# A change to a kernel

A Trainium2 kernel in raw Bass for eight cores. Each change is traced through the code before it is run; then its result is given, and at the end why.

## The inputs

The reference program's inputs, by name, type and shape, before any split over the cores:

~~~text
L0_attn_x: float32 [2, 1024, 128]
L0_attn_W_qkv: float32 [128, 384]
L0_attn_b_qkv: float32 [384]
L0_attn_W_proj: float32 [128, 128]
L0_attn_b_proj: float32 [128]
L0_ffn_gate_w: float32 [128, 16]
L0_ffn_gate_b: float32 [16]
L0_ffn_shared_wg: float32 [128, 64]
L0_ffn_shared_wu: float32 [128, 64]
L0_ffn_shared_wd: float32 [64, 128]
L0_ffn_experts_wg: float32 [16, 128, 64]
L0_ffn_experts_wu: float32 [16, 128, 64]
L0_ffn_experts_wd: float32 [16, 64, 128]
~~~

## The kernel

This version passes the check below. Parts that the changes do not touch are left out, as marked.

~~~python
from contextlib import ExitStack
import numpy as np
from concourse import mybir
F32 = mybir.dt.float32
F32R = mybir.dt.float32r
BF16 = mybir.dt.bfloat16
ALU = mybir.AluOpType
ACT = mybir.ActivationFunctionType
AX_X = mybir.AxisListType.X
CORES = 8
P = 128
B, T, C = 2, 1024, 128
H = 16
DH = C // H
E = 16
I = 64
NCH = E // 2
N = NCH + 1
EPS = 1e-5
SHARING = CORES // B
OWN = T // SHARING
NT = T // P
NI = OWN // P
SLAB = 512
NS = T // SLAB
TPS = SLAB // P
BANK = 512
GH = 4
NG = H // GH
JW = 32
VW = 16
DV = DH + 1
VT = H * VW + JW - VW
COPIES = 4
STAGED = 2
FIXED = COPIES - 1
KEYS = T + OWN
RAW = T + SLAB
AGAIN = SLAB
SEL = 96
SCALE = float(DH) ** -0.5
def slopes():
    start = 2.0 ** (-(2.0 ** -(np.log2(H) - 3)))
    return np.array([start * start ** i for i in range(H)], np.float32)
def two_parts(a):
    a = np.asarray(a, np.float64)
    m, e = np.frexp(a)
    high = np.ldexp(np.round(m * 4096) / 4096, e)
    return [high.astype(np.float32), (a - high).astype(np.float32)]
def order_of(core):
    r = core % SHARING
    own = np.arange(r * OWN, (r + 1) * OWN)
    return np.concatenate([own.reshape(NI, P)[::-1].reshape(-1), np.setdiff1d(np.arange(T), own)])
def key_columns(core):
    pos = order_of(core)
    at = np.concatenate([pos[:SLAB], pos[:OWN], pos[SLAB:]])
    block = np.full(KEYS, NI - 1)
    block[AGAIN:AGAIN + OWN] = 0
    return at, block
def key_column(p, s, i):
    if p == 1:
        return AGAIN + OWN + s * P
    return (AGAIN if s < NI and i == 0 else 0) + s * P
def positions(core):
    sl = slopes().astype(np.float64)
    pos = order_of(core)
    first = pos[:OWN].min()
    at, block = key_columns(core)
# ... lines 69 to 78 left out
        q_all[:, :, :, 2 + n, FIXED] = part
    for n, part in enumerate(two_parts(-sl * since[:, :, None])):
        q_all[:, :, :, 4 + n, FIXED] = part
    return {"q_all": q_all.reshape(P, -1), "k_fixed": k_fixed.reshape(GH * DH, RAW)}
def tables():
    bf = mybir.dt.np(BF16)
    sl = slopes().astype(np.float64)
    d = np.abs(np.arange(P)[:, None] - np.arange(P)[None, :])
    table = -0.5 * sl[None, :, None] * d[:, None, :]
    sel = np.zeros((SEL, NCH, 2, I), bf)
    for e in range(E):
        sel[[e, E + e, 2 * E + e], e // 2, e % 2, :] = 0.5
    return {
        "identity_bf": np.eye(P).astype(bf),
        "select": sel.reshape(SEL, NCH * P),
        "decay": table.reshape(P, -1).astype(np.float32),
        "decay_exp": np.exp(table).reshape(P, -1).astype(np.float32),
    }
EARLY = {"identity": P, "gate_w": E, "gate_b": E}
LATE = {"w_q": C, "w_k": C, "w_v": C, "w_proj": C, "b_q": C, "b_k": 1, "b_v": 1, "b_proj": C}
GU = P + NCH * 2 * P
GU_FIRST, GU_SECOND = P + 2 * P, P + 4 * 2 * P
A_, B_, SHARED_, DOWN_, C_ = range(5)
def lay_out(w):
    early = {"identity": np.eye(P, dtype=np.float32), "gate_w": w["gate_w"], "gate_b": np.tile(w["gate_b"], (P, 1))}
    late = {
        "w_q": w["W_qkv"][:, :C], "w_k": w["W_qkv"][:, C:2 * C], "w_v": w["W_qkv"][:, 2 * C:], "w_proj": w["W_proj"],
        "b_q": np.tile(w["b_qkv"][:C], (P, 1)), "b_k": w["b_qkv"][C:2 * C].reshape(C, 1),
        "b_v": w["b_qkv"][2 * C:].reshape(C, 1), "b_proj": np.tile(w["b_proj"], (P, 1)),
    }
    def chunks(a):
        return a.reshape(NCH, 2, C, I).transpose(2, 0, 1, 3).reshape(C, NCH, P)
    experts = np.stack([chunks(w["experts_wg"]), chunks(w["experts_wu"])], axis=2).reshape(C, NCH * 2 * P)
    return {
        "early": np.concatenate([early[k] for k in EARLY], axis=1),
        "late": np.concatenate([late[k] for k in LATE], axis=1),
        "gate_up": np.concatenate([w["shared_wg"], w["shared_wu"], experts], axis=1),
        "down": np.ascontiguousarray(w["experts_wd"].reshape(NCH, P, C).transpose(1, 0, 2)).reshape(P, NCH * C),
        "shared_down": w["shared_wd"],
    }
def by_partition(tokens):
    return tokens.reshape(-1, P, C).transpose(1, 0, 2).reshape(P, -1)
def columns(array, widths):
    views, at = [], 0
    for width in widths.values():
        views.append(array[:, at:at + width])
        at += width
    return views
def chunk_of(e, ns):
    return e // NCH * N + e % NCH + 1
PARTS2 = ((0, 0), (1, 0), (0, 1))
LINKS = 5
DOWN_LAG = 2
DEPTH2 = 4
RING = 4
HID = 3
SLABS_TILES = GH * NI
PAIR = 2
UNITS = GH * TPS // PAIR
LEAD = 18
TURN_AT = {0: 6, 1: 5, 2: 2, 3: 2}
TURN_LATER = 3
THIRD = 2 * UNITS
SIXTH = 6 * UNITS
ACT_SUMS = 5
SLOTS = 4
DECAYS = 2
LAST = NS * NG
def build_program(nc, d, x_in, x_out):
    with ExitStack() as ctx:
        def sem(name):
            return ctx.enter_context(nc.semaphore(name))
        def sb(name, cols, dt=F32):
            return ctx.enter_context(nc.sbuf_tensor(name, [P, cols], dt))[:, :]
# ... lines 153 to 155 left out
        early, late = sb("early", sum(EARLY.values())), sb("late", sum(LATE.values()))
        ident, gate_w, gate_b = columns(early, EARLY)
        w_q, w_k, w_v, w_proj, b_q, b_k, b_v, b_proj = columns(late, LATE)
        ident_bf = sb("identity_bf", P, BF16)
        select = sb("select", NCH * P, BF16)
        w_gu = [sb(f"w_gate_up_{k}", GU, F32R) for k in ("high", "low")]
        w_dn = [sb(f"w_down_{k}", (NCH + 1) * C, F32R) for k in ("high", "low")]
        w_gate = sb("w_route_parts", 2 * E, F32R)
        half_power = sb("half_power", NT)
# ... lines 165 to 181 left out
        hid_parts = [[sb(f"hidden_{k}{c}", SLAB, F32R) for c in range(RING)] for k in ("high", "low")]
        out_sb = sb("out_sum", SLAB)
# ... lines 184 to 212 left out
        ps = ctx.enter_context(nc.psum_tensor("psum", [P, 8 * BANK], F32))
        bank = [ps[:, b * BANK:(b + 1) * BANK] for b in range(8)]
        gate_ps, up_ps, wt_ps, aux_ps, shared_ps, out_ps = bank[0:2], bank[2:4], bank[4], bank[5], bank[6], bank[7]
        score_ps, acc_ps = bank[2:4], bank[4][:, 0:OWN]
        mx_ps, yt_ps = bank[6][:, 0:OWN], bank[6][:, OWN:2 * OWN]
        def mx_of(G):
            return mx_ps if G > 0 else acc_ps
        def tile_of(b):
            return bank[(0, 1, 7)[b % 3]]
        def score_of(u):
            if u >= SIXTH:
                return bank[(1, 7, 0, 3, 5, 2)[(u - SIXTH) % 6]]
            return bank[(2, 3)[u % 2]] if u < THIRD else bank[(5, 2, 3)[(u - THIRD) % 3]]
        def score_before(u):
            if u >= SIXTH:
                return u - 6
            return u - 2 if u < THIRD else u - 3
        def logits_of(F, s):
            return (wt_ps, aux_ps)[s][:, 0:F.tps * 2 * E].rearrange("p (n k e) -> p n k e", n=F.tps, k=2)
# ... lines 232 to 242 left out
            def __init__(self, nth, nth_low, tile, tiles, bank_, turned, turned_low, loaded=None):
                self.nth, self.nth_low, self.tile, self.tiles, self.loaded = nth, nth_low, tile, tiles, loaded
                cols = slice(tiles.start * P, tiles.stop * P)
                self.ps = bank_[:, 0:len(tiles) * P]
                self.turned = turned[:, cols]
                self.low = None if turned_low is None else turned_low[:, cols]
        stats_s, var_s, eps_s, rstd_s, xn_s, xn_ps_s, xt_s, xt_low_s = (
            sem(f"norm_{k}") for k in ("stats", "var", "eps", "rstd", "xn", "turned", "xt", "xt_low"))
        class Ffn:
            def __init__(self, name, ns, width, norms):
                self.ns, self.width, self.norms, self.tps = ns, width, norms, width // P
                self.tiles = [slice(s * self.tps, (s + 1) * self.tps) for s in range(ns)]
                self.cols = [slice(s * width, (s + 1) * width) for s in range(ns)]
                (self.logits_s, self.z_s, self.tanh_s, self.link_s, self.chosen_s, self.split_s, self.parts_s,
                 self.wt_ps_s, self.wt_s, self.gate_s, self.silu_s, self.up_s, self.gated_s, self.w_s, self.hid_s,
                 self.high_s, self.low_s, self.down_s, self.sum_s, self.turned_s, self.half_s, self.x_s) = (
                    sem(f"{name}_{k}") for k in (
                        "logits", "z", "tanh", "link", "chosen", "split", "parts", "wt_psum", "wt", "gate", "silu",
                        "up", "gated", "weights", "hidden", "hidden_high", "hidden_low", "down", "sum", "turned",
                        "half", "x_new"))
        def tiles_of(s):
            return range(s * TPS, (s + 1) * TPS)
# ... lines 265 to 267 left out
        ffn1, ffn2 = Ffn("ffn1", NS, SLAB, norm1), Ffn("ffn2", 1, OWN, [norm3])
# ... lines 269 to 285 left out
        store_s = sem("store")
        def piece(raw, w, at, size, rows=P):
            return raw, w[0][0:rows, at:at + size], w[1][0:rows, at:at + size]
        PIECES = [piece(raw_gu[:, 0:GU_FIRST], w_gu, 0, GU_FIRST),
# ... lines 290 to 292 left out
        def rows_of_head(j):
            return slice(j * JW, (j + 1) * JW)
        def exps_of(w):
            return PAIR * (w + 1)
        def gate_of(F, e):
            return gate_ps[e % 2] if F is ffn1 else bank[e % DEPTH2][:, 0:OWN]
        def up_of(F, e):
            return up_ps[e % 2] if F is ffn1 else bank[e % DEPTH2][:, OWN:2 * OWN]
        def weights_of(F, e):
            return wt_ps if F is ffn1 else (wt_ps, aux_ps)[e % 2][:, 0:OWN]
        def rows_of(c):
            return slice(0, I) if c == 0 else slice(0, P)
        def weights_low(eng, n):
            raw, high, low = PIECES[n]
            eng.wait_ge(high_s[n], 1)
            eng.tensor_tensor(low, raw, high.bitcast(F32), ALU.subtract).then_inc(low_s[n], 1)
        def split_weights(eng, F, s):
            t = F.tiles[s]
            w, p, r = wts[:, t], wts_parts[:, t], sig[:, t, 0:E]
            eng.wait_ge(F.chosen_s, s + 1)
            scale = inv[:, t].unsqueeze(2).to_broadcast([P, F.tps, E])
            eng.tensor_tensor(p[:, :, 0], w, scale, ALU.mult)
            eng.tensor_tensor(r, w, scale, ALU.mult).then_inc(F.split_s, 1)
            eng.wait_ge(F.split_s, 2 * s + 1)
            eng.tensor_tensor(p[:, :, 1], r, p[:, :, 0], ALU.subtract)
            eng.tensor_tensor(w, r, p[:, :, 0], ALU.subtract).then_inc(F.split_s, 1)
            eng.wait_ge(F.split_s, 2 * s + 2)
            eng.tensor_tensor(p[:, :, 2], w, p[:, :, 1], ALU.subtract).then_inc(F.parts_s, 1)
        def split_hidden(eng, F, n, done):
            rows = rows_of(n % N)
            eng.wait_ge(F.high_s, n + 1)
            eng.tensor_tensor(hid_parts[1][n % RING][rows, 0:F.width], hid[n % HID][rows, 0:F.width],
                              hid_parts[0][n % RING][rows, 0:F.width].bitcast(F32), ALU.subtract).then_inc(done, 1)
        with nc.Block() as block:
            @block.sync
            def _(sp):
                def load_decay(g):
                    at = g % DECAYS * GH
                    sp.dma_start(decay[:, at:at + GH, 2 * P:3 * P],
                                 d["decay"].rearrange("p (h t) -> p h t", h=H)[:, g * GH:(g + 1) * GH]
                                 ).then_inc(decay_s[g % DECAYS], 16)
                def load_rows(s, g, copy, part):
                    times = 2 if s == 0 else 1
                    rows = raw_rows[copy::COPIES, g % STAGED, s * T:s * T + times * SLAB]
                    source = k_parts[part][g * JW:(g + 1) * JW].unsqueeze(1).to_broadcast([JW, times, SLAB])
                    sp.dma_start(rows.rearrange("p (n t) -> p n t", n=times), source).then_inc(rows_s[s][g], 16)
                def load_group(s, g):
                    if g >= STAGED:
                        sp.wait_ge(rows_done_s[s], g - STAGED + 1)
                    for copy in range(FIXED):
                        part = 0 if copy < 2 else 1
                        sp.wait_ge((k_high_s, k_low_s)[part], s + 1)
                        load_rows(s, g, copy, part)
                sp.dma_start(x[:, 0:TPS], x_in[:, 0:TPS]).then_inc(x_in_s[0], 16)
                sp.dma_start(raw_gu[:, 0:GU_FIRST], d["gate_up"][:, 0:GU_FIRST]).then_inc(raw_s[A_], 16)
                sp.dma_start(raw_gu[:, GU_FIRST:GU_SECOND],
                             d["gate_up"][:, GU_FIRST:GU_SECOND]).then_inc(raw_s[B_], 16)
                sp.dma_start(x[:, TPS:], x_in[:, TPS:]).then_inc(x_in_s[1], 16)
                sp.dma_start(ident_bf, d["identity_bf"]).then_inc(ident_bf_s, 16)
                sp.dma_start(select[0:SEL], d["select"]).then_inc(select_s, 16)
                sp.dma_start(raw_sd, d["shared_down"]).then_inc(raw_s[SHARED_], 16)
                sp.dma_start(raw_dn, d["down"]).then_inc(raw_s[DOWN_], 16)
                sp.dma_start(raw_gu[:, GU_SECOND:], d["gate_up"][:, GU_SECOND:]).then_inc(raw_s[C_], 16)
                sp.dma_start(late, d["late"]).then_inc(late_s, 16)
                sp.dma_start(q_all, d["q_all"]).then_inc(rows_init_s, 16)
                sp.dma_start(raw_rows[FIXED::COPIES],
                             d["k_fixed"].unsqueeze(1).to_broadcast([GH * DH, STAGED, RAW])).then_inc(rows_init_s, 16)
                sp.dma_start(decay_exp, d["decay_exp"].rearrange("p (h t) -> p h t", h=H)).then_inc(decay_exp_s, 16)
                sp.wait_ge(zeros_s, 4)
                for g in range(DECAYS):
                    load_decay(g)
                for g in range(NG):
                    load_group(0, g)
                for g in range(DECAYS):
                    sp.wait_ge(tile_free_s, (g + 1) * SLABS_TILES)
                    load_decay(g + DECAYS)
                for g in range(NG):
                    load_group(1, g)
                sp.wait_ge(ffn2.x_s, 1)
                sp.dma_start(x_out, x[:, 0:NI]).then_inc(store_s, 16)
                sp.wait_ge(store_s, 16)
            @block.gpsimd
            def _(pool):
                def inverse_deviation(L):
                    t = slice(L.tiles.start, L.tiles.stop)
                    pool.wait_ge(eps_s, L.nth + 1)
                    pool.tensor_tensor(rstd[:, t], var_eps[:, t], half_power[:, t], ALU.pow).then_inc(rstd_s, 1)
                def minus_mean(L):
                    t = slice(L.tiles.start, L.tiles.stop)
                    pool.wait_ge(rstd_s, L.nth + 1)
                    pool.tensor_tensor(shift[:, t], negated[:, t], rstd[:, t], ALU.mult).then_inc(shift_s, 1)
                def split_query():
                    q = q_all.rearrange("p (t c) -> p t c", c=COPIES)
                    pool.wait_ge(q_full_s, 1)
                    pool.wait_ge(rows_init_s, 32)
                    pool.tensor_copy(q[:, :, 0:3:2].bitcast(F32R),
                                     q_full.unsqueeze(2).to_broadcast([P, OWN, 2])).then_inc(q_high_s, 1)
                    pool.wait_ge(q_high_s, 1)
                    pool.tensor_tensor(q[:, :, 1], q_full, q[:, :, 0], ALU.subtract).then_inc(q_low_s, 1)
                def round_rows(s, g):
                    cols = slice(0, SLAB + OWN) if s == 0 else slice(SLAB + OWN, KEYS)
                    size = cols.stop - cols.start
                    pool.wait_ge(rows_init_s, 32)
                    pool.wait_ge(rows_s[s][g], 16 * FIXED)
                    pool.tensor_copy(k_rows[:, g, cols],
                                     raw_rows[:, g % STAGED, s * T:s * T + size]).then_inc(rows_done_s[s], 1)
                def heads_of(g, done, before):
                    for j in range(GH):
                        rows = rows_of_head(j)
                        pool.wait_ge(done, before + j)
                        pool.tensor_copy(q_heads[rows, g, j], q_turned[rows, g]).then_inc(done, 1)
                def plain_heads():
                    pool.wait_ge(q_copied_s, 1)
                    heads_of(1, q_heads_s, 0)
                    pool.wait_ge(q_heads_s, GH)
                def heads_less_top(G):
                    pool.wait_ge(top_copied_s, G + 1)
                    heads_of(G % NG, top_rows_s, G * GH)
                    pool.wait_ge(top_rows_s, (G + 1) * GH)
                def split_maxima(G):
                    p, g = divmod(G, NG)
                    if p == 0:
                        pool.wait_ge(tile_free_s, (G + 1) * SLABS_TILES)
                    else:
                        pool.wait_ge(merged_s, G - NG + 1)
                    heads = q_blocks[:, :, g].rearrange("p i (j r) -> p i j r", j=GH)
                    high, low = heads[:, :, :, FIXED], heads[:, :, :, COPIES + FIXED]
                    tops = top[:, G * SLABS_TILES:(G + 1) * SLABS_TILES].rearrange("p (j i) -> p i j", j=GH)
                    pool.tensor_copy(high.bitcast(F32R), tops).then_inc(top_link_s, 1)
                    pool.wait_ge(top_link_s, G + 1)
                    pool.tensor_tensor(low, tops, high, ALU.subtract).then_inc(top_parts_s, 1)
                def own_tile(g, s):
                    w = g * TPS + s
                    pool.wait_ge(exp_s, exps_of(w))
                    block_ = probs[:, w % SLOTS, :, s * P:(s + 1) * P]
                    pool.tensor_tensor(block_, block_, decay_exp[:, g * GH:(g + 1) * GH], ALU.mult).then_inc(decayed_s, 1)
                def delta(g):
                    b0, b1 = (slice(n * SLABS_TILES, (n + 1) * SLABS_TILES) for n in (g, NG + g))
                    pool.wait_ge(merged_s, g + 1)
                    pool.tensor_tensor(factor[:, b0], top[:, b0], top[:, b1], ALU.subtract).then_inc(delta_s, 1)
                def zeros(n):
                    quarter = DECAYS * GH * (P + SLAB) // 4
                    pool.memset(decay_all[:, n * quarter:(n + 1) * quarter], 0.0).then_inc(zeros_s, 1)
                def scale_first(g):
                    pool.wait_ge(factor_s, g + 1)
                    pool.wait_ge(y_read_s, g + 1)
                    f = factor[:, g * SLABS_TILES:(g + 1) * SLABS_TILES].rearrange("p (j i) -> p i j", j=GH)
                    pool.tensor_tensor(y_first[:, g], y_first[:, g], f.unsqueeze(3).to_broadcast([P, NI, GH, DV]),
                                       ALU.mult).then_inc(scaled_s, 1)
# ... lines 442 to 490 left out
                for G in range(LAST):
                    p, g = divmod(G, NG)
                    if G >= 2 and G + 1 < LAST:
                        split_maxima(G + 1)
                    if G == 2:
# ... lines 496 to 512 left out
                    if p == 1:
                        scale_first(g)
                    if G + 1 >= NG and G + 1 < LAST:
                        delta(G + 1 - NG)
                inverse_deviation(norm3)
                for n in range(N - 1):
                    split_hidden(pool, ffn2, n, ffn2.low_s)
            @block.scalar
            def _(act):
                def weights_high(n):
                    raw, high, _ = PIECES[n]
                    act.wait_ge(raw_s[n], 16)
                    act.activation(high, raw, ACT.Copy).then_inc(high_s[n], 1)
                def turned(L):
                    act.wait_ge(xn_ps_s, L.nth + 1)
                    act.activation(L.turned, L.ps, ACT.Copy).then_inc(xt_s, 1)
                def normalise(L, k):
                    act.wait_ge(shift_s, L.nth)
                    for n in L.tiles[k:k + 1]:
                        act.activation(x_n[:, n], x[:, n], ACT.Identity, bias=shift[:, n:n + 1],
                                       scale=rstd[:, n:n + 1]).then_inc(xn_s, 1)
                def tanh(F, s):
                    act.wait_ge(F.z_s, s + 1)
                    act.activation(wts[:, F.tiles[s]], wts[:, F.tiles[s]], ACT.Tanh, scale=0.5).then_inc(F.tanh_s, 1)
                def weights_out(F, s):
                    act.wait_ge(F.wt_ps_s, s + 1)
                    act.wait_ge(wt_zero_s, 1)
                    act.activation(wT[0:3 * E, F.cols[s]],
                                   aux_ps[0:3 * E].bitcast(BF16)[:, F.cols[s]], ACT.Copy).then_inc(F.wt_s, 1)
                def silu_of(F, n):
                    s, c = divmod(n, N)
                    rows = rows_of(c)
                    gate = shared_ps[rows, 0:F.width] if c == 0 else gate_of(F, n - s - 1)
                    if F is ffn2 and c > 0:
                        act.wait_ge(F.up_s, n)
                    else:
                        act.wait_ge(F.gate_s, n + 1)
                    if n >= HID:
                        act.wait_ge(F.hid_s, n - HID + 1)
                    act.activation(silu[n % HID][rows, 0:F.width], gate, ACT.Silu).then_inc(F.silu_s, 1)
                def hidden_high(F, n):
                    rows = rows_of(n % N)
                    if n >= RING:
                        act.wait_ge(F.down_s, n - RING + 1)
                    act.wait_ge(F.hid_s, n + 1)
                    act.activation(hid_parts[0][n % RING][rows, 0:F.width], hid[n % HID][rows, 0:F.width],
                                   ACT.Copy).then_inc(F.high_s, 1)
                def sum_out(F, s):
                    act.wait_ge(F.down_s, (s + 1) * N)
                    if s > 0:
                        act.wait_ge(F.turned_s, s)
                    act.activation(out_sb[:, 0:F.width], out_ps[:, 0:F.width], ACT.Copy).then_inc(F.sum_s, 1)
                def keys_high(s):
                    act.wait_ge(k_ps_s, s + 1)
                    if s > 0:
                        for g in range(NG):
                            act.wait_ge(rows_s[0][g], 16 * FIXED)
                    act.activation(k_parts[0].bitcast(F32R), aux_ps, ACT.Identity, bias=b_k).then_inc(k_high_s, 1)
                def first_heads():
                    act.wait_ge(q_zeros_s, NG)
                    act.wait_ge(q_turned_s, 1)
                    for j in range(2):
                        rows = rows_of_head(j)
                        act.activation(q_heads[rows, 0, j], score_ps[0][rows, 0:OWN], ACT.Copy).then_inc(first_act_s, 1)
                def query_out():
                    act.wait_ge(first_dve_s, 2)
                    act.activation(q_turned[:, 1], score_ps[0][:, OWN:2 * OWN], ACT.Copy).then_inc(q_copied_s, 1)
                def later_heads(g):
                    act.wait_ge(q_turned_s, 2)
                    for j in range(GH):
                        rows = rows_of_head(j)
                        act.activation(q_heads[rows, g, j], score_ps[1][rows, (g - 2) * OWN:(g - 1) * OWN],
                                       ACT.Copy).then_inc(later_heads_s, 1)
                def values(s):
                    act.wait_ge(v_s, s + 1)
                    act.wait_ge(v_ones_s, 1)
                    act.activation(v_heads[:, s * TPS:(s + 1) * TPS, :, 0:DH],
                                   aux_ps.rearrange("p (t h k) -> p t h k", t=TPS, h=H), ACT.Copy).then_inc(v_done_s, 1)
                def maxima(G):
                    act.wait_ge(top_turned_s, G + 1)
                    if G == 1:
                        act.wait_ge(q_heads_s, GH)
                    elif G >= NG:
                        act.wait_ge(top_rows_s, (G - NG + 1) * GH)
                    act.activation(q_turned[:, G % NG], mx_of(G), ACT.Copy).then_inc(top_copied_s, 1)
                def exp(u):
                    w, pair = divmod(u, PAIR)
                    if w >= SLOTS:
                        act.wait_ge(pv_s, w - SLOTS + 1)
                    act.wait_ge(score_s, u + 1)
                    act.activation(probs[:, w % SLOTS, 2 * pair:2 * pair + 2],
                                   score_of(u).rearrange("p (j t) -> p j t", j=2), ACT.Exp).then_inc(exp_s, 1)
                def sums(G):
                    act.wait_ge(pv_s, (G + 1) * TPS)
                    if G >= 2:
                        act.wait_ge(y_turned_s, G - 1)
                    act.activation(y_sb[:, G % 2], acc_ps, ACT.Copy).then_inc(y_s, 1)
                def factors(g):
                    act.wait_ge(delta_s, g + 1)
                    b = slice(g * SLABS_TILES, (g + 1) * SLABS_TILES)
                    act.activation(factor[:, b], factor[:, b], ACT.Exp).then_inc(factor_s, 1)
# ... lines 614 to 630 left out
                for n in range(NS * N):
# ... lines 632 to 641 left out
                    if n == 10:
                        sum_out(ffn1, 0)
                    if n == 12:
                        for k in range(TPS):
# ... lines 646 to 652 left out
                query_out()
                sum_out(ffn1, 1)
                later_heads(2)
                values(0)
# ... lines 657 to 659 left out
                for G in range(LAST):
                    for k in range(UNITS):
# ... lines 662 to 668 left out
                            keys_high(1)
                        if u == 10:
                            values(1)
                        if k == 4 and 0 < G <= ACT_SUMS:
                            sums(G - 1)
                        if k == TURN_AT.get(G, TURN_LATER) and G + 1 < LAST:
                            maxima(G + 1)
                        if k == 1 and G >= NG:
                            factors(G - NG)
                act.activation(small[:, 1:2], small[:, 0:1], ACT.Silu)
                act.wait_ge(proj_turned_s, 1)
                act.activation(yT, gate_ps[0][:, 0:OWN], ACT.Identity, bias=b_v).then_inc(proj_yt_s, 1)
                turned(norm3)
                tanh(ffn2, 0)
                for n in range(HID):
                    silu_of(ffn2, n)
                weights_out(ffn2, 0)
                for n in range(N):
                    if n > 0 and n + 2 < N:
                        silu_of(ffn2, n + 2)
                    hidden_high(ffn2, n)
                sum_out(ffn2, 0)
            @block.vector
            def _(dve):
                def moments(L):
                    tile_stats(L)
                    mean_var(L)
                    t = slice(L.tiles.start, L.tiles.stop)
                    dve.wait_ge(var_s, L.nth + 1)
                    if L in norm2 or L is norm1[1]:
                        dve.tensor_scalar(negated[:, t], mv[:, t, 0], -1.0, None, ALU.mult)
                    dve.tensor_scalar(var_eps[:, t], mv[:, t, 1], EPS, None, ALU.add).then_inc(eps_s, 1)
                def tile_stats(L):
                    if L.loaded is not None:
                        dve.wait_ge(L.loaded, 16)
                    for n in L.tiles:
                        ins = dve.bn_stats(stats[:, 6 * n:6 * (n + 1)], x[:, n])
                    ins.then_inc(stats_s, 1)
                def mean_var(L):
                    dve.wait_ge(stats_s, L.nth + 1)
                    for n in L.tiles:
                        ins = dve.bn_aggr(mv[:, n], stats[:, 6 * n:6 * (n + 1)])
                    ins.then_inc(var_s, 1)
                def normalise(L):
                    dve.wait_ge(rstd_s, L.nth + 1)
                    for n in L.tiles:
                        dve.tensor_scalar(x_n[:, n], x[:, n], mv[:, n, 0:1], rstd[:, n:n + 1],
                                          ALU.subtract, ALU.mult).then_inc(xn_s, 1)
                def turned_low(L):
                    dve.wait_ge(xt_s, L.nth + 1)
                    dve.tensor_tensor(L.low, L.ps, L.turned.bitcast(F32), ALU.subtract).then_inc(xt_low_s, 1)
                def logits(F, s):
                    w, ps_ = wts[:, F.tiles[s]], logits_of(F, s)
                    dve.wait_ge(F.logits_s, s + 1)
                    dve.tensor_tensor(w, ps_[:, :, 1], gate_b.unsqueeze(1).to_broadcast([P, F.tps, E]),
                                      ALU.add).then_inc(F.link_s, 1)
                    dve.wait_ge(F.link_s, LINKS * s + 1)
                    dve.tensor_tensor(w, w, ps_[:, :, 0], ALU.add).then_inc(F.z_s, 1)
# ... lines 727 to 743 left out
                def gated_of(F, n):
                    s, c = divmod(n, N)
                    e = n - s - 1
                    dve.wait_ge(F.silu_s, n + 1)
                    dve.wait_ge(F.up_s, e + 1)
                    if e >= 2:
                        dve.wait_ge(F.hid_s, chunk_of(e - 2, F.ns) + 1)
                    dve.tensor_tensor(gated[e % 2][:, 0:F.width], silu[n % HID][:, 0:F.width], up_of(F, e),
                                      ALU.mult).then_inc(F.gated_s, 1)
                def hidden_of(F, n):
                    s, c = divmod(n, N)
                    rows, e = rows_of(c), n - s - 1
                    to = hid[n % HID][rows, 0:F.width]
                    if n >= HID:
                        dve.wait_ge(F.low_s, n - HID + 1)
                    if c == 0:
                        dve.wait_ge(F.silu_s, n + 1)
                        dve.scalar_tensor_tensor(to, silu[n % HID][rows, 0:F.width], 0.5, shared_ps[I:2 * I, 0:F.width],
                                                 ALU.mult, ALU.mult).then_inc(F.hid_s, 1)
                        return
                    dve.wait_ge(F.gated_s, e + 1)
                    dve.wait_ge(F.w_s, e + 1)
                    dve.tensor_tensor(to, gated[e % 2][:, 0:F.width], weights_of(F, e), ALU.mult).then_inc(F.hid_s, 1)
                def chunk(F, n):
                    if n % N > 0:
                        gated_of(F, n)
                    hidden_of(F, n)
                def half_normal(F, s):
                    t = F.tiles[s]
                    dve.scalar_tensor_tensor(x[:, t], x_n[:, t], 0.5, x[:, t],
                                             ALU.mult, ALU.add).then_inc(F.half_s, 1)
                def update(F, s):
                    dve.wait_ge(F.half_s, s + 1)
                    dve.wait_ge(F.turned_s, s + 1)
                    t = F.tiles[s]
                    dve.tensor_tensor(x[:, t], shared_ps[:, 0:F.width].rearrange("p (n c) -> p n c", n=F.tps), x[:, t],
                                      ALU.add).then_inc(F.x_s, 1)
                def keys_low(s):
                    high, low = k_parts
                    dve.wait_ge(k_high_s, s + 1)
                    dve.scalar_tensor_tensor(low, aux_ps, b_k, high, ALU.add,
                                             ALU.subtract).then_inc(k_low_s, 1)
                def query():
                    dve.wait_ge(q_ps_s, 1)
                    dve.wait_ge(scaled_q_s, 1)
                    dve.tensor_tensor(q_full.rearrange("p (i c) -> p i c", i=NI),
                                      shared_ps[:, 0:OWN].rearrange("p (i c) -> p i c", i=NI),
                                      b_q.unsqueeze(1).to_broadcast([P, NI, C]), ALU.add).then_inc(q_full_s, 1)
                def first_heads():
                    dve.wait_ge(q_zeros_s, NG)
                    dve.wait_ge(q_turned_s, 1)
                    for j in range(2, GH):
                        rows = rows_of_head(j)
                        dve.tensor_copy(q_heads[rows, 0, j], score_ps[0][rows, 0:OWN]).then_inc(first_dve_s, 1)
                def tile(b):
                    G, r = divmod(b, SLABS_TILES)
                    p, g = divmod(G, NG)
# ... lines 801 to 812 left out
                def merge(G):
                    b0, b1 = (slice(n * SLABS_TILES, (n + 1) * SLABS_TILES) for n in (G - NG, G))
                    dve.wait_ge(tile_free_s, b1.stop)
                    dve.scalar_tensor_tensor(top[:, b1], top[:, b1], 0.0, top[:, b0],
                                             ALU.max, ALU.add).then_inc(merged_s, 1)
# ... lines 818 to 910 left out
            def _(pe):
                def turn(L):
                    for k, n in enumerate(L.tiles):
                        pe.wait_ge(xn_s, L.tile + k + 1)
                        ins = pe.transpose(L.ps[:, k * P:(k + 1) * P], x_n[:, n], ident)
                    ins.then_inc(xn_ps_s, 1)
                def logits(F, s):
                    pe.wait_ge(xt_low_s, F.norms[s].nth_low + 1)
                    to = logits_of(F, s)
                    for k in range(F.tps):
                        cols = slice((s * F.tps + k) * P, (s * F.tps + k + 1) * P)
                        pe.matmul(to[:, k].rearrange("p w e -> p (w e)"), xT[0][:, cols], w_gate, start=True,
                                  stop=False, skip_group_check=True)
                        ins = pe.matmul(to[:, k, 0], xT[1][:, cols], w_gate[:, 0:E], start=False, stop=True,
                                        skip_group_check=True)
                    ins.then_inc(F.logits_s, 1)
                def turn_weights(F, s):
                    pe.wait_ge(F.parts_s, s + 1)
                    if s > 0:
                        pe.wait_ge(F.wt_s, s)
                    for n in range(F.tiles[s].start, F.tiles[s].stop):
                        ins = pe.transpose(aux_ps[0:3 * E].bitcast(BF16)[:, n * P:(n + 1) * P],
                                           wts_parts[:, n].rearrange("p k e -> p (k e)"), ident_bf)
                    ins.then_inc(F.wt_ps_s, 1)
                def product(F, out, at, s):
                    for k, (a, b) in enumerate(PARTS2):
                        ins = pe.matmul(out, w_gu[a][:, at:at + P], xT[b][:, F.cols[s]], start=(k == 0), stop=(k == 2))
                    return ins
                def gate_up(F, n):
                    s, c = divmod(n, N)
                    e = n - s - 1
                    if F is ffn1 and n == 0:
                        pe.wait_ge(low_s[A_], 1)
                    if c == 0:
                        if s > 0:
                            pe.wait_ge(F.hid_s, (s - 1) * N + 1)
                        product(F, shared_ps[:, 0:F.width], 0, s).then_inc(F.gate_s, 1)
                        return
                    at = P + (c - 1) * 2 * P
                    if F is ffn1 and s == 0 and at == GU_FIRST:
                        pe.wait_ge(low_s[B_], 1)
                    if F is ffn1 and s == 0 and at == GU_SECOND:
                        pe.wait_ge(low_s[C_], 1)
                    depth = 2 if F is ffn1 else DEPTH2
                    if F is ffn2:
                        if e >= depth:
                            pe.wait_ge(F.gated_s, e - depth + 1)
                        product(F, gate_of(F, e), at, s)
                        product(F, up_of(F, e), at + P, s).then_inc(F.up_s, 1)
                        return
                    if e >= depth:
                        pe.wait_ge(F.silu_s, chunk_of(e - 2, F.ns) + 1)
                    product(F, gate_of(F, e), at, s).then_inc(F.gate_s, 1)
                    if e >= depth:
                        pe.wait_ge(F.gated_s, e - 1)
                    product(F, up_of(F, e), at + P, s).then_inc(F.up_s, 1)
                def weights(F, n):
                    s, c = divmod(n, N)
                    e = n - s - 1
                    if c == 0:
                        return
                    if c == 1:
                        pe.wait_ge(F.wt_s, s + 1)
                    if e == 0:
                        pe.wait_ge(F.z_s, 1)
                    back = 1 if F is ffn1 else 2
                    if e >= back:
                        pe.wait_ge(F.hid_s, chunk_of(e - back, F.ns) + 1)
                    pe.matmul(weights_of(F, e), select[0:SEL, (c - 1) * P:c * P], wT[0:SEL, F.cols[s]],
                              start=True, stop=True).then_inc(F.w_s, 1)
                def down(F, n):
                    s, c = divmod(n, N)
                    rows, at = rows_of(c), (NCH if c == 0 else c - 1) * C
                    if c == 0 and s > 0:
                        pe.wait_ge(F.sum_s, s)
                    if n == 0:
                        pe.wait_ge(low_s[SHARED_], 1)
                    if n == 1:
                        pe.wait_ge(low_s[DOWN_], 1)
                    pe.wait_ge(F.high_s, n + 1)
                    for k, (a, b) in enumerate(PARTS2):
                        if b == 1 and n == F.ns * N - 1:
                            pe.wait_ge(last_hidden_low_s, (ffn1, ffn2).index(F) + 1)
                        elif b == 1:
                            pe.wait_ge(F.low_s, n + 1)
                        ins = pe.matmul(out_ps[:, 0:F.width], w_dn[a][rows, at:at + C],
                                        hid_parts[b][n % RING][rows, 0:F.width],
                                        start=(c == 0 and k == 0), stop=(c == NCH and k == 2), skip_group_check=True)
                    ins.then_inc(F.down_s, 1)
                def turn_sum(F, s):
                    pe.wait_ge(F.sum_s, s + 1)
                    if s > 0:
                        pe.wait_ge(F.x_s, s)
                    pe.wait_ge(F.hid_s, min((s + 1) * N, (F.ns - 1) * N) + 1)
                    if F is ffn1 and s == NS - 1:
                        pe.wait_ge(q_full_s, 1)
                    for k in range(F.tps):
                        ins = pe.transpose(shared_ps[:, k * P:(k + 1) * P], out_sb[:, k * P:(k + 1) * P], ident)
                    ins.then_inc(F.turned_s, 1)
                def keep_clock(bank_, times):
                    for _ in range(times):
                        pe.matmul(bank_, w_gu[0][:, 0:P], xT[0][:, T - SLAB:], start=True, stop=True)
                def start_clock(times):
                    for _ in range(times):
                        pe.matmul(score_ps[1], wT[:, 0:P], wT[:, 0:SLAB], start=True, stop=True)
                def keep_warm(times):
                    for _ in range(times):
                        pe.matmul(out_ps, w_gu[0][:, 0:P], xT[0][:, 0:SLAB], start=True, stop=True)
                def chunks(F, before=lambda n: None, beside=lambda n: None, last=lambda n: None):
                    for n in range(F.ns * N):
                        before(n)
                        depth = 2 if F is ffn1 else DEPTH2
                        if F is ffn2 and n + 1 < N:
                            weights(F, n + 1)
                        if 0 < n < F.ns * N - depth:
                            gate_up(F, n + depth)
                        if F is ffn1 and n + 1 < NS * N:
                            weights(F, n + 1)
                        beside(n)
                        for m in (n - DOWN_LAG, n - DOWN_LAG + 1) if n % N == 0 else (n - DOWN_LAG,):
                            if n >= DOWN_LAG and (n - DOWN_LAG) % N != N - 1:
                                down(F, m)
                    for n in range(F.ns * N - DOWN_LAG, F.ns * N):
                        last(n)
                        down(F, n)
                def keys(s):
                    pe.matmul(aux_ps, w_k, xT2[:, s * SLAB:(s + 1) * SLAB], start=True, stop=True).then_inc(k_ps_s, 1)
                def query():
                    for i in range(NI):
                        ins = pe.matmul(shared_ps[:, i * P:(i + 1) * P], xT2[:, i * P:(i + 1) * P], w_q,
                                        start=True, stop=True)
                    ins.then_inc(q_ps_s, 1)
                def turn_query(n):
                    if n == NS * N - 2:
                        pe.wait_ge(q_low_s, 1)
                        pe.wait_ge(ffn1.gated_s, NS * NCH)
                        for half in range(2):
                            for k in range(2 * NI):
                                g, i = 2 * half + k // NI, k % NI
                                ins = pe.transpose(score_ps[half][:, k * P:(k + 1) * P], q_blocks[:, i, g], ident)
                            ins.then_inc(q_turned_s, 1)
                    else:
                        pe.wait_ge(k_low_s, 1)
                        values(0)
                def values(s):
                    for n in range(TPS):
                        at = (s * TPS + n) * P
                        ins = pe.matmul(aux_ps[:, n * P:(n + 1) * P], xT2[:, at:at + P], w_v, start=True, stop=True)
                    ins.then_inc(v_s, 1)
                def before(n):
                    if n == 11:
                        turn_sum(ffn1, 0)
                    if n == 13:
                        pe.wait_ge(ffn1.wt_s, NS)
                        turn(norm2[0])
# ... lines 1066 to 1079 left out
                def tile(b):
# ... lines 1081 to 1098 left out
                    pe.matmul(tile_of(b), q_heads[:, g, j, i * P:(i + 1) * P],
                              k_rows[:, g, at:at + SLAB], start=True, stop=True).then_inc(tile_s, 1)
                def turn_maxima(G):
                    if G == 1:
                        pe.wait_ge(ffn1.x_s, NS)
                    if G > 0:
                        pe.wait_ge(top_copied_s, G)
                    if G > 2:
                        pe.wait_ge(y_read_s, G - 2)
                    pe.wait_ge(top_parts_s, G + 1)
                    for i in range(NI):
                        ins = pe.transpose(mx_of(G)[:, i * P:(i + 1) * P], q_blocks[:, i, G % NG], ident)
                    ins.then_inc(top_turned_s, 1)
# ... lines 1112 to 1161 left out
                def turn_sums(G):
                    pe.wait_ge(y_s, G + 1)
                    pe.wait_ge(top_copied_s, min(G + 3, LAST))
                    if G > 0:
                        pe.wait_ge(y_read_s, G)
                    for i in range(NI):
                        ins = pe.transpose(yt_ps[:, i * P:(i + 1) * P], y_sb[:, G % 2, i * P:(i + 1) * P], ident)
                    ins.then_inc(y_turned_s, 1)
# ... lines 1170 to 1189 left out
                keep_warm(3)
                chunks(ffn1, before, beside, turn_query)
                pe.wait_ge(ffn1.hid_s, NS * N)
                tile(0)
                tile(1)
                turn_sum(ffn1, 1)
                for b in range(2, 11):
                    tile(b)
# ... lines 1198 to 1202 left out
                for G in range(LAST):
                    for k in range(UNITS):
# ... lines 1205 to 1219 left out
                        if u == 10:
                            pe.wait_ge(k_low_s, NS)
                            values(1)
                        if k == TURN_AT.get(G, TURN_LATER) and G + 1 < LAST:
                            turn_maxima(G + 1)
                        if k % 4 == 3 and 3 < u < LAST * UNITS - 1:
                            pv(u // 2 - 3)
                            pv(u // 2 - 2)
                        if u == LAST * UNITS - 3:
                            pv(LAST * TPS - 4)
                        if u == LAST * UNITS - 1:
                            pv(LAST * TPS - 3)
                        if k == 6 and G > 0:
                            turn_sums(G - 1)
                for w in range(LAST * TPS - 2, LAST * TPS):
                    pv(w)
                turn_sums(LAST - 1)
                pe.wait_ge(exp_s, LAST * UNITS)
                keep_clock(score_ps[1], 4)
                pe.wait_ge(y_out_s, NG)
                for i in range(NI):
                    ins = pe.transpose(gate_ps[0][:, i * P:(i + 1) * P], y[:, i], ident)
                ins.then_inc(proj_turned_s, 1)
                pe.wait_ge(proj_yt_s, 1)
                for i in range(NI):
                    ins = pe.matmul(gate_ps[1][:, i * P:(i + 1) * P], yT[:, i * P:(i + 1) * P], w_proj,
                                    start=True, stop=True)
                ins.then_inc(proj_s, 1)
                keep_clock(out_ps, 10)
                turn(norm3)
                keep_clock(out_ps, 4)
                logits(ffn2, 0)
                gate_up(ffn2, 0)
                pe.wait_ge(x_proj_s, 1)
                for n in range(1, DEPTH2 + 1):
                    gate_up(ffn2, n)
                turn_weights(ffn2, 0)
                chunks(ffn2)
                turn_sum(ffn2, 0)
WEIGHTS = {"W_qkv": "L0_attn_W_qkv", "b_qkv": "L0_attn_b_qkv", "W_proj": "L0_attn_W_proj", "b_proj": "L0_attn_b_proj",
           "gate_w": "L0_ffn_gate_w", "gate_b": "L0_ffn_gate_b", "shared_wg": "L0_ffn_shared_wg",
           "shared_wu": "L0_ffn_shared_wu", "shared_wd": "L0_ffn_shared_wd", "experts_wg": "L0_ffn_experts_wg",
           "experts_wu": "L0_ffn_experts_wu", "experts_wd": "L0_ffn_experts_wd"}
def build(nc, shapes):
    d = {key: nc.dram_tensor(name, shape, dt, kind="ExternalInput").ap() for key, name, shape, dt in shapes}
    out = nc.dram_tensor("out_0_dram", (P, NI * C), F32, kind="ExternalOutput").ap()
    tiled = "p (n c) -> p n c"
    build_program(nc, d, d["x"].rearrange(tiled, c=C), out.rearrange(tiled, c=C))
def kernel(**inputs):
    import concourse.bacc as bacc
    from concourse.bass_utils import run_bass_kernel_spmd
    x = np.asarray(inputs["L0_attn_x"])
    shared = {**tables(), **lay_out({key: np.asarray(inputs[name]) for key, name in WEIGHTS.items()})}
    in_maps, shapes = [], []
    for core in range(CORES):
        own = {"x": by_partition(x[core // SHARING][order_of(core)]), **positions(core), **shared}
        in_maps.append({f"in_{k}_dram": np.ascontiguousarray(a) for k, a in own.items()})
        shapes = [(k, f"in_{k}_dram", a.shape, mybir.dt.from_np(a.dtype)) for k, a in own.items()]
    nc = bacc.Bacc("TRN2", target_bir_lowering=False, num_devices=1)
    build(nc, shapes)
    r = run_bass_kernel_spmd(nc, in_maps, core_ids=list(range(CORES)))
    out = np.empty((B, T, C), np.float32)
    for core in range(CORES):
# ... lines 1283 to 1286 left out
~~~

## The check

Each version is built for the chip and then run in the instruction-level simulator with its race detector on. The run must end, and the outputs must be finite and agree with the reference within bounds. A version can fail by a data race, a semaphore race, a deadlock, NaN or inf, wrong values, a read of memory that it has not written, or a refusal by the build. The simulator fills memory that was never written with NaN and refuses most reads of bytes that still belong to an earlier tile.

## Change 1, to the kernel above

~~~diff
--- before.py
+++ after.py
@@ -97,6 +97,7 @@
 EARLY = {"identity": P, "gate_w": E, "gate_b": E}
 LATE = {"w_q": C, "w_k": C, "w_v": C, "w_proj": C, "b_q": C, "b_k": 1, "b_v": 1, "b_proj": C}
 GU = P + NCH * 2 * P
+TOKEN = 3
 GU_FIRST, GU_SECOND = P + 2 * P, P + 4 * 2 * P
 A_, B_, SHARED_, DOWN_, C_ = range(5)
 def lay_out(w):
@@ -558,7 +559,7 @@
                     act.activation(hid_parts[0][n % RING][rows, 0:F.width], hid[n % HID][rows, 0:F.width],
                                    ACT.Copy).then_inc(F.high_s, 1)
                 def sum_out(F, s):
-                    act.wait_ge(F.down_s, (s + 1) * N)
+                    act.wait_ge(F.down_s, (s + 1) * N if F is ffn1 else N - TOKEN)
                     if s > 0:
                         act.wait_ge(F.turned_s, s)
                     act.activation(out_sb[:, 0:F.width], out_ps[:, 0:F.width], ACT.Copy).then_inc(F.sum_s, 1)
@@ -687,7 +688,8 @@
                     if n > 0 and n + 2 < N:
                         silu_of(ffn2, n + 2)
                     hidden_high(ffn2, n)
-                sum_out(ffn2, 0)
+                    if n == N - TOKEN:
+                        sum_out(ffn2, 0)
             @block.vector
             def _(dve):
                 def moments(L):
@@ -988,15 +990,31 @@
                     if n == 1:
                         pe.wait_ge(low_s[DOWN_], 1)
                     pe.wait_ge(F.high_s, n + 1)
+                    by_token = F is ffn2 and n >= N - TOKEN
                     for k, (a, b) in enumerate(PARTS2):
                         if b == 1 and n == F.ns * N - 1:
                             pe.wait_ge(last_hidden_low_s, (ffn1, ffn2).index(F) + 1)
                         elif b == 1:
                             pe.wait_ge(F.low_s, n + 1)
+                        if by_token:
+                            for i in range(NI):
+                                ins = pe.matmul(shared_ps[:, i * P:(i + 1) * P],
+                                                hid_parts[b][n % RING][rows, i * P:(i + 1) * P],
+                                                w_dn[a][rows, at:at + C], start=(n == N - TOKEN and k == 0 and i == 0),
+                                                stop=(n == N - 1 and k == 2 and i == NI - 1), skip_group_check=True)
+                            continue
                         ins = pe.matmul(out_ps[:, 0:F.width], w_dn[a][rows, at:at + C],
                                         hid_parts[b][n % RING][rows, 0:F.width],
-                                        start=(c == 0 and k == 0), stop=(c == NCH and k == 2), skip_group_check=True)
-                    ins.then_inc(F.down_s, 1)
+                                        start=(c == 0 and k == 0),
+                                        stop=(c == (NCH if F is ffn1 else NCH - TOKEN) and k == 2),
+                                        skip_group_check=True)
+                    ins.then_inc(F.turned_s if by_token and n == N - 1 else F.down_s, 1)
+                def add_sum(n):
+                    if n == N - TOKEN + 1:
+                        pe.wait_ge(ffn2.sum_s, 1)
+                        for i in range(NI):
+                            pe.matmul(shared_ps[:, i * P:(i + 1) * P], out_sb[:, i * P:(i + 1) * P], ident,
+                                      start=False, stop=False, skip_group_check=True)
                 def turn_sum(F, s):
                     pe.wait_ge(F.sum_s, s + 1)
                     if s > 0:
@@ -1254,8 +1272,7 @@
                 for n in range(1, DEPTH2 + 1):
                     gate_up(ffn2, n)
                 turn_weights(ffn2, 0)
-                chunks(ffn2)
-                turn_sum(ffn2, 0)
+                chunks(ffn2, last=add_sum)
 WEIGHTS = {"W_qkv": "L0_attn_W_qkv", "b_qkv": "L0_attn_b_qkv", "W_proj": "L0_attn_W_proj", "b_proj": "L0_attn_b_proj",
            "gate_w": "L0_ffn_gate_w", "gate_b": "L0_ffn_gate_b", "shared_wg": "L0_ffn_shared_wg",
            "shared_wu": "L0_ffn_shared_wu", "shared_wd": "L0_ffn_shared_wd", "experts_wg": "L0_ffn_experts_wg",
~~~

### Trace

1. The hunks in order.
- Constants: `TOKEN = 3`, so N - TOKEN = 6 with N = 9.
- `sum_out`: the `down_s` threshold becomes 6 for ffn2 and stays (s+1)*9 for ffn1.
- ACT tail: `sum_out(ffn2, 0)` moves inside the loop, after `hidden_high(ffn2, 6)`.
- `down`: for ffn2 with n = 6, 7, 8 the operands swap and the output goes to `shared_ps` (bank 6). The `out_ps` (bank 7) stop moves to c = 5. The last increment goes to `turned_s`.
- New `add_sum`: waits `sum_s` and adds `out_sb` times `ident` into bank 6.
- PE tail: `chunks(ffn2, last=add_sum)`, with `turn_sum(ffn2, 0)` removed.

2. The PE order for ffn2 (ns = 1, N = 9, width 256, NI = 2) follows from `chunks`. Trips n = 2..8 call `down(n - 2)`, which gives down 0..6. The closing loop covers n = 7 and 8: `last(7)`, `down(7)`, `last(8)`, `down(8)`. `add_sum` acts only at n = 7, so it falls between down 6 and down 7. Down 0..5 write `out_ps` and raise `down_s` to 6. Down 6 and 7 raise it to 8. Down 8 raises `turned_s` to 1.

3. Is the sum copied out before bank 7 is complete? `sum_out` waits for `down_s` >= 6. One engine makes these increments, and the Trainium skill states that matmuls complete in program order, so the sixth is the last matmul of down 5. Its stop flag is at c == NCH - TOKEN = 5, k = 2, which is that matmul. Down 6 onwards uses bank 6. `gate_of` and `up_of` use banks 0..3 for ffn2, the weights use banks 4 and 5, and the `keep_clock(out_ps, ...)` calls precede `gate_up(ffn2, 0)`. Nothing printed on PE meets the ACT read of bank 7.

4. Does the ACT queue block in a cycle at the moved `sum_out`?
- ACT has then issued high parts 0..6 and silus up to 8: at n = 6, `n + 2 < N` reads 8 < 9, so `silu_of(8)` goes first. That silu needs `up_s` >= 8, from gate_up(8) at PE trip 4, and `hid_s` >= 6.
- To reach down 5, PE runs trip 7: `weights(8)` has e = 7, chunk_of(5, 1) = 6, so it waits for `hid_s` >= 7. `hidden_high(6)` already needed that value, and DVE chunk 6 needs `low_s` >= 4.
- Down 5 needs `high_s` >= 6 and `low_s` >= 6. Pool supplies the latter after high 5. None of these comes after `sum_out` on ACT.
- PE then runs down 6 with `high_s` >= 7 and `low_s` >= 7, and waits for `sum_s` >= 1, which depends only on down 5.
- `hidden_high(7)` and `hidden_high(8)` follow on ACT and feed down 7 and 8. Hidden 8 on DVE needs `low_s` >= 6, which is already met.

No cycle among the printed lines.

5. Do ring slots stay protected now that down 8 no longer raises `down_s`? `hidden_high(n)` waits for `down_s` >= n - 3, hence 3, 4, 5 for n = 6, 7, 8. All three come from down 0..4. The low half for n is written after `high_s` >= n + 1, which carries the same protection. The largest printed threshold is 6 and the final value is 8. The DVE producer of `last_hidden_low_s` is left out, but the PE wait for value 2 before the third part of down 8 is unchanged.

6. Bank 6 still holds the shared gate and up of chunk 0. Who has finished reading when down 6 overwrites it? The removed `turn_sum` held a `hid_s` >= 1 wait. PE still has direct `hid_s` waits: `weights(3)` has e = 2 and chunk_of(0, 1) = 1, so it waits for 2. That covers DVE's read of `shared_ps[I:2 * I]`. The ACT silu of chunk 0 precedes that DVE instruction through `silu_s`. Both reads are ordered before down 6.

7. Is accumulation in bank 6 right with one start for two column groups? The start is at n = 6, k = 0, i = 0, output columns 0..127 over all 128 partitions. Columns 128..255 have bits set by `product`. The Trainium skill, under PSUM, says `first_mm` clears bits for the whole 2 KiB bank over the quadrants written. So i = 1 meets clear bits and overwrites, while its columns are disjoint from i = 0. Parts k = 1, 2 add. `add_sum` adds with start False, and down 7 and 8 add. No later start touches bank 6, since gate_up(0) ran long before and all other ffn2 work has other banks. The partial sum is added exactly once.

8. Does the swapped product have the right orientation and shape? A matmul gives lhsT.T @ rhs. For n = 6..8, `rows` is 0..127. The hidden slice is [128 hidden, 128 tokens] and the weight slice [128 hidden, 128 channels], so the result is [tokens, channels]. That is what the removed transpose delivered. The pairs (0,0), (1,0), (0,1) still pair weight part `a` with hidden part `b`. Both operands are F32R tiles in SBUF, each output is 512 bytes, and the two lie in one bank. Stationary width is 128. For chunk 6, `at` is 5*C, matching the old column.

9. The same question for `add_sum`: `out_sb` is [channels, tokens], so `out_sb.T @ ident` is [tokens, channels], the wanted form. Both are F32, and `ident` is the first view of `early`, an fp32 identity used by the fp32 transposes. `out_sb` columns 0..255 are all written by `sum_out` before `sum_s` rises. Its former readers on PE, the ffn1 transpose among them, come before down 5, whose increment ACT waits for. Rounding differs only in the order of additions. Mixing fp32 and fp32r matmuls in one accumulation is not forbidden by the Trainium skill, and both write fp32 PSUM.

10. Can DVE `update(ffn2, 0)` read bank 6 early? It waits for `turned_s` >= 1. In `down`, `ins` after the k loop is the matmul of k = 2, i = 1 for n = 8. The conditional selects `turned_s` only there, so every earlier bank-6 matmul has completed. No other ffn2 `turned_s` increment is left. The DVE call site is left out, but its printed wait suffices and `half_s` is untouched.

11. Does ffn1 change? `by_token` requires `F is ffn2`, the stop test returns NCH, and its `sum_out` threshold remains 9 or 18. ffn1's `turn_query` is still its `last`. It is untouched.

12. No fault was found. The riskiest access is the i = 1 matmul of down 6, start False over stale gate data. It closes through `start=(n == N - TOKEN and k == 0 and i == 0)`, which clears the whole bank first. Next is the moved ACT wait, satisfied by down 5 independently of later ACT work. What remains open is a builder rule on mixed groups or an unseen DVE wait. The forecast is a pass.

Verdict before the run: it passes the check (chance of passing: 90 in 100).

### Result

The version passed the check. It also gave the right result on a Trainium2 chip.

## Why change 1 passed

A near version failed with a data race:

~~~text
PsumBankConflict: PSUM bank conflict (core 0): Activation READ(psum) and the earlier PE WRITE(psum) both use PSUM bank 7, partitions 0-31, and nothing orders them: the earlier instruction is PE instruction #701 and engine Activation is only synchronized with PE instructions through #697.
Prior Instruction I-2644 :  PE Matmult out=[dt.float32@psum_set+3968:[[4096, 128], [1, 128]]] in=[dt.float32r@w_down_low_set+640:[[1152, 128], [1, 128]], dt.float32r@hidden_high2_set+128:[[512, 128], [1, 128]]] start_tensor_calc=False stop_tensor_calc=False tile_size=(128, 128) tile_position=(0, 0) 
[cut]
~~~

From that version to this one:

~~~diff
--- before.py
+++ after.py
@@ -779,6 +779,5 @@
                     dve.wait_ge(F.turned_s, s + 1)
                     t = F.tiles[s]
-                    total = shared_ps[:, 0:F.width] if F is ffn1 else out_ps[:, OWN:2 * OWN]
-                    dve.tensor_tensor(x[:, t], total.rearrange("p (n c) -> p n c", n=F.tps), x[:, t],
+                    dve.tensor_tensor(x[:, t], shared_ps[:, 0:F.width].rearrange("p (n c) -> p n c", n=F.tps), x[:, t],
                                       ALU.add).then_inc(F.x_s, 1)
                 def keys_low(s):
@@ -1000,5 +999,5 @@
                         if by_token:
                             for i in range(NI):
-                                ins = pe.matmul(out_ps[:, OWN + i * P:OWN + (i + 1) * P],
+                                ins = pe.matmul(shared_ps[:, i * P:(i + 1) * P],
                                                 hid_parts[b][n % RING][rows, i * P:(i + 1) * P],
                                                 w_dn[a][rows, at:at + C], start=(n == N - TOKEN and k == 0 and i == 0),
@@ -1015,5 +1014,5 @@
                         pe.wait_ge(ffn2.sum_s, 1)
                         for i in range(NI):
-                            pe.matmul(out_ps[:, OWN + i * P:OWN + (i + 1) * P], out_sb[:, i * P:(i + 1) * P], ident,
+                            pe.matmul(shared_ps[:, i * P:(i + 1) * P], out_sb[:, i * P:(i + 1) * P], ident,
                                       start=False, stop=False, skip_group_check=True)
                 def turn_sum(F, s):
~~~

The place where this could most easily break is the bank that holds the by-token products. `sum_out(ffn2, 0)` waits only for `N - TOKEN` = 6 counts of `down_s`, so ACT reads `out_ps` (bank 7) while PE may already run chunk 6. That is safe only if chunk 6 writes another bank. The line `ins = pe.matmul(shared_ps[:, i * P:(i + 1) * P],` puts it in bank 6.

The near version wrote `out_ps[:, OWN + i * P:OWN + (i + 1) * P]` instead: other columns, same bank 7. Its message shows a PE write to bank 7 with `hidden_high2_set+128` and `w_down_low_set+640`. That is ring slot 6 % 4 = 2, i = 1, and weight column 5 * C = 640, so chunk 6 with k = 1. ACT was synchronized only through PE instruction #697. Chunk 6 issues two matmuls for each k, so k = 1, i = 1 is its fourth, #701, and #697 is the last matmul of `down` 5. That is the sixth count of `down_s`, for which the ffn2 `sum_out` waits. The message does not name the reader, but that wait and its read of `out_ps` identify it.

The deciding rule is on the PSUM skill page and in the message: engines must be kept apart by bank and quadrant, disjoint columns included. In bank 6 the old readers are covered too. The silu of chunk 0 and DVE's read of `shared_ps[I:2 * I, 0:F.width]` precede `hid_s` 1, and PE waits for at least 2 before `down` 6.

The trace in hindsight. The forecast was right. Step 3 decided it, by placing chunk 6 onwards in bank 6 while ACT reads bank 7; step 6 closed the old readers of bank 6. The pass settles the doubt in step 12 about mixed fp32 and fp32r matmuls in one group, for the builder and for this chip run, and the doubt about an unseen DVE wait. Steps 5 and 10 rested partly on left-out DVE lines.

To carry over. When a copy-out of an accumulator is moved ahead of later matmuls, check that those matmuls write a different PSUM bank, not merely different columns, and that the new bank's former readers are ordered before its first write.
